# A change to a kernel

A Trainium2 kernel in raw Bass. Each change is traced through the code before it is run; then its result is given, and at the end why.

## The inputs

From the reference program:

~~~python
kernel_name = 'mk_metaformer_d1_conv_nchw768_r4_6ead0f'
~~~

The reference program's inputs, by name, type and shape:

~~~text
x: float32 [8, 192, 16, 16]
L0_conv_Wq: float32 [192, 192]
L0_conv_Wk: float32 [192, 192]
L0_conv_Wv: float32 [192, 192]
L0_conv_Wo_w: float32 [192, 192]
L0_conv_Wo_b: float32 [192]
L0_conv_rel_pos_bias: float32 [12, 225]
L0_conv_rel_coords: int32 [64, 64]
L0_ffn_Ws: float32 [192, 9]
L0_ffn_bs: float32 [9]
L0_ffn_W1: float32 [9, 192, 768]
L0_ffn_b1: float32 [9, 768]
L0_ffn_W2: float32 [9, 768, 192]
L0_ffn_b2: float32 [9, 192]
~~~

## The kernel

This version passes the check below. Parts that the changes do not touch are left out, as marked.

~~~python
from contextlib import ExitStack
import concourse.bass as bass
from concourse import mybir
F32 = mybir.dt.float32
F16 = mybir.dt.float16
I32 = mybir.dt.int32
U32 = mybir.dt.uint32
ALU = mybir.AluOpType
ACT = mybir.ActivationFunctionType
AX = mybir.AxisListType.X
B, C, IMG = 8, 192, 16
WS, NH = 8, 12
HD = C // NH
L = WS * WS
T = 128
NT = B * IMG * IMG // T
TPI = IMG * IMG // T
CH = 96
NE, FF = 9, 768
NF = FF // 128
NR = (NT * T + (NE - 1) * (T - 1)) // T
TBL = (2 * WS - 1) ** 2
TH = (TBL + 1) // 2
HG = 4
RG = HG * HD
GW = HG * L
HEAD_GROUPS = (0, 2, 1)
NP = NH // 2
PAIRS = [g * HG // 2 + n for g in HEAD_GROUPS for n in range(HG // 2)]
VW = HD + 1
PASSES = ((0, 0), (0, 1), (1, 0))
SF = 64.0
S_SCALE = 1.0 / float(HD) ** 0.5
LC = C - 128
TAIL = 128 - LC
HW = C + LC
XW = HW + C + TAIL
ONE = HW + C
KB = LC + 2
ER = 32
HI, MIX, BIAS, LO = range(4)
X_HI, X_MIX, X_LO, X_BIAS = range(4)
PACKED = ((HI, X_HI, 128), (LO, X_HI, 128), (HI, X_LO, 128), (MIX, X_MIX, 128), (BIAS, X_BIAS, KB))
def packed_transposes(pe, bank, rows, ident16):
    for block in range(4):
        mm = pe.transpose(bank[:, block, :], rows[:, block * 128:(block + 1) * 128], ident16[:, :])
    return mm
def to_windows(ap):
    return ap.rearrange("p (w i j) -> p i w j", w=2, j=WS)
def to_raster(ap):
    return ap.rearrange("p (i w j) -> p w i j", w=2, j=WS)
def build(nc, x, Wq, Wk, Wv, Wo_w, Wo_b, rpb, rel, Ws, bs, W1, b1, W2, b2, out):
    xs = nc.dram_tensor("sorted_tokens", ((NR + NT) * T, XW), F16, kind="Internal").ap()
    ys = nc.dram_tensor("sorted_outputs", (NR * T, C), F32, kind="Internal").ap()
    b1_rows = nc.dram_tensor("b1_rows", (2, NE, FF), F16, kind="Internal").ap()
    bias_by_head = nc.dram_tensor("bias_by_head", (NH, L, L), F32, kind="Internal").ap()
    with ExitStack() as whole:
        def sbw(name, shape, dt):
            return whole.enter_context(nc.sbuf_tensor(name, shape, dt))
        def sem(name):
            return whole.enter_context(nc.semaphore(name))
# ... lines 62 to 69 left out
        w2s = sbw("w2s", [128, NE, 2, NF, C], F16)
        x2 = sbw("x2", [128, NT, C], F32)
        xhl = sbw("xhl", [128, NT, XW], F16)
        xhT = sbw("xhT", [128, NT, 4, T], F16)
# ... lines 74 to 86 left out
def attention(nc, g):
    (ident, ident16, ones16, w1s, w2s,  x2, xhl, xhT, lg, tri, ltm, eio, kio, jio, xs) = (
        g[n] for n in ("ident", "ident16", "ones16", "w1s", "w2s", "x2", "xhl", "xhT",
                       "lg", "tri", "ltm", "eio", "kio", "jio", "xs"))
    b2s, pid, w1stage, w2stage = (g[n] for n in ("b2s", "pid", "w1stage", "w2stage"))
# ... lines 92 to 95 left out
    VB = 4
    XI = 2
    HOT_E, WATT_E = NE - 6, NE - 2
    SB = 3
    HP = 32
    LG = L // 4
    with ExitStack() as ctx:
        def sb(name, shape, dt):
            return ctx.enter_context(nc.sbuf_tensor(name, shape, dt))
        def pb(name, cols, dt=F32):
            return ctx.enter_context(nc.psum_tensor(name, [128, cols], dt))
        def sem(name):
            return ctx.enter_context(nc.semaphore(name))
        xin = sb("xin", [CH, XI, 2, IMG * IMG], F32)
        xn = sb("xn", [128, C], F32)
        xnT = sb("xnT", [CH, 2, 2, T], F32)
        q = sb("q", [128, 2, 2, T], F32)
# ... lines 113 to 118 left out
        oT = sb("oT", [CH + 1, 2, T], F32)
        xhf = sb("xhf", [128, C], F32)
        bias = sb("bias", [128, NH * L], F32)
        wT = sb("wT", [CH, 2, 3 * C], F32)
        woT = sb("woT", [CH + 1, 2, C], F32)
        ws16 = sb("ws16", [128, 4, NE], F16)
        mask8 = sb("mask8", [128, 2 * HG], F32)
        mask = sb("mask", [128, HG], F32)
        tab16 = sb("tab16", [TH, 2, 2, HP], F16)
        minus_row = sb("minus_row", [128, 1], F32)
        stat = sb("stat", [128, 2, 2, 6], F32)
        mv = sb("mv", [128, 2, 2, 2], F32)
        rstd = sb("rstd", [128, 2, 2], F32)
        minus_half = sb("minus_half", [128, 1], F32)
        mx = sb("mx", [128, 2, NH], F32)
        rden = sb("rden", [128, NH], F32)
        zeros = xhT[:, NT - 2:, :, :].rearrange("p t b n -> p (t b n)")[:, 0:FF]
        HL = L // 2
        idx = [xhl[:, :, :].rearrange("p t c -> p (t c)")[:, 0:2 * HL * L].bitcast(I32),
            x2[:, :, :].rearrange("p t c -> p (t c)")[:, NT * C - HL * L:NT * C].bitcast(I32)]
        room = xhT[:, :, :, :].rearrange("p t b n -> p (t b n)").bitcast(F32)
        tab = room[0:NH, 0:2 * TH]
        wsr = room[:, 256:256 + 3 * NE].rearrange("p (b e) -> p b e", b=3)
        b2stage = room[:, 512:512 + C]
        b1stage = room[0:NE, 1024:1024 + FF]
# ... lines 144 to 198 left out
        rstd1a = sem("rstd1a")
        rstd1 = sem("rstd1")
        xn_ready = sem("xn_ready")
        xnT_mm = sem("xnT_mm")
        xnT_ready = sem("xnT_ready")
        qk_mm = sem("qk_mm")
# ... lines 205 to 224 left out
        rstd2a = sem("rstd2a")
        rstd2 = sem("rstd2")
        xh_ready = sem("xh_ready")
        xh_hi = sem("xh_hi")
        xh_lo = sem("xh_lo")
        xhT_mm = sem("xhT_mm")
        xhT_ready = sem("xhT_ready")
        lg_mm = sem("lg_mm")
        lg_kept = sem("lg_kept")
        PE_PROGRAM = (("x_to_tokens", 0), ("project_values", 1), ("weights_to_keys_1", 4),
                      ("output_projection", 5), ("xh_to_channels", 7), ("project", 1), ("scores", 2),
                      ("attend", 4), ("logits", 7), ("normed_to_channels", 0),
                      ("weights_to_keys_0", 3), ("attended_to_channels", 4))
        ACT_PROGRAM = (("keep_x", 0), ("keep_attendedT", 5), ("keep_values_0", 1), ("split", 0),
                       ("keep_queries", 1), ("keep_xhT", 7), ("exponentials", 3), ("xh_high", 6), ("split", 0),
                       ("keep_normedT", 0), ("weightsT_0", 3))
        DVE_PROGRAM = (("statistics_1", 0), ("keep_values_1", 1), ("weightsT_1", 4),
                       ("residual", 5), ("split", 0), ("xh", 6), ("normed", 0), ("head_blocks", 1), ("add_bias", 2),
                       ("normalise", 4), ("keep_logits", 7), ("row_max", 2), ("split", 0))
        POOL_PROGRAM = (("rstd_1", 0), ("softmax_shift", 3), ("split", 0), ("rstd_2", 5), ("xh_low", 6),
                        ("split", 0))
        STEPS = NT + 1 + max(lag for program in (PE_PROGRAM, ACT_PROGRAM, DVE_PROGRAM, POOL_PROGRAM)
                             for _, lag in program)
        QUARTERS = 4 * (NE - 1)
        FIRST_SPLIT = 2
        STEPS = max(STEPS, FIRST_SPLIT + QUARTERS // 2)
        BIAS_BANKS = (p_s[:, 0:512], p_s[:, 512:1024])
        def values(h):
            return p_v[h * L:(h + 1) * L, 0:C].rearrange("p (w n d) -> p w n d", w=2, n=NP)
        def score_cols(place):
            return slice(place * GW, (place + 1) * GW)
        def stages(step, program, functions, split):
            by_name = {f.__name__: f for f in functions}
            quarter = 2 * (step - FIRST_SPLIT)
            for name, lag in program:
                if name == "split":
                    if 0 <= quarter < QUARTERS:
                        split(quarter // 4, (0, 2, 1, 3)[quarter % 4])
                        quarter += 1
                elif 0 <= step - lag < NT:
                    by_name[name](step - lag)
        def ahead(stage, t, other):
            names = [name for name, _ in PE_PROGRAM]
            lags = dict(PE_PROGRAM)
            n = t + lags[stage] - lags[other] + (names.index(other) < names.index(stage))
            return max(0, min(n, NT))
        block = ctx.enter_context(nc.Block())
        @block.sync
        def _(sp):
            def packed(stage, weights, loaded):
                sp.dma_start(stage[:, HI, :], weights[0:128]).then_inc(loaded, 16)
                for half in range(2):
                    sp.dma_start(stage[half * LC:(half + 1) * LC, MIX, :], weights[128:C]).then_inc(loaded, 16)
            def image(b):
                if b >= XI:
                    sp.wait_ge(xT_mm, TPI * (b - XI + 1))
                sp.dma_start(xin[:, b % XI, :, :],
                             x[b].rearrange("(k c) i j -> c k (i j)", k=2)).then_inc(x_loaded[b % XI], 16)
            def bias_to_queries():
                sp.wait_ge(bias_kept, 2)
                for j in range(4):
                    sp.dma_start(bias_by_head[:, j * LG:(j + 1) * LG, :].rearrange("h l m -> h (l m)"),
                                 bias_rows[HP * j:HP * j + NH, :, :].rearrange("h b c -> h (b c)")
                                 ).then_inc(bias_stored, 16)
                sp.wait_ge(bias_stored, 16 * 4)
                for w in range(2):
                    sp.dma_start(bias[w * L:(w + 1) * L, :].rearrange("l (h m) -> l h m", h=NH),
                                 bias_by_head.rearrange("h l m -> l h m")).then_inc(bias_ready, 16)
# ... lines 293 to 309 left out
            sp.wait_ge(consts0, 7)
            sp.dma_start(w1s[LC:128, :, BIAS, :], zeros[LC:128, :].unsqueeze(1).to_broadcast([128 - LC, NE, FF])
                         ).then_inc(w1_zeroed, 16)
            for e in range(NE):
# ... lines 314 to 341 left out
        def _(pool):
# ... lines 343 to 362 left out
            pool.wait_ge(consts0, 13)
            pool.tensor_tensor(mask[:, :], mask8[:, 0:HG], mask8[:, HG:2 * HG], ALU.add).then_inc(consts0, 1)
            pool.iota(minus_row[:, :], [[0, 1]], base=0, channel_multiplier=-1,
                      allow_small_or_imprecise_dtypes=True).then_inc(consts0, 1)
# ... lines 367 to 370 left out
            pool.iota(jio[:, :], [[1, NR]], base=0, channel_multiplier=0,
                      allow_small_or_imprecise_dtypes=True).then_inc(consts0, 1)
            pool.iota(pid[:, :], [[0, 1]], base=0, channel_multiplier=1,
                      allow_small_or_imprecise_dtypes=True).then_inc(consts0, 1)
            pool.memset(ltm[:, :, 0:1], 0.0).then_inc(consts0, 1)
            pool.wait_ge(consts0, 19)
            pool.memset(ones16[:, :], 1.0).then_inc(consts, 1)
            def softmax_shift(t):
                pool.wait_ge(s_max, t + 1)
                s = sc[:, t % SB, :].rearrange("p (h m) -> p h m", h=NH)
                pool.tensor_tensor(s, s, mx[:, t % 2, :].unsqueeze(2).to_broadcast([128, NH, L]),
                                   ALU.subtract).then_inc(s_sub, 1)
            def inverse_deviation(t, ln, eps, ready, shifted, done):
                r = rstd[:, ln, t % 2:t % 2 + 1]
                pool.wait_ge(ready, t + 1)
                pool.tensor_scalar(r, mv[:, ln, t % 2, 1:2], eps, None, ALU.add).then_inc(shifted, 1)
                pool.wait_ge(shifted, t + 1)
                pool.tensor_tensor(r, r, minus_half[:, :], ALU.pow).then_inc(done, 1)
            def rstd_1(t):
                if t >= 2:
                    pool.wait_ge(xn_ready, t - 1)
                inverse_deviation(t, 0, 1e-6, mv1, rstd1a, rstd1)
            def rstd_2(t):
                if t >= 2:
                    pool.wait_ge(xh_ready, t - 1)
                inverse_deviation(t, 1, 1e-5, mv2, rstd2a, rstd2)
            def xh_low(t):
                pool.wait_ge(xh_hi, t + 1)
                pool.tensor_tensor(xhl[:, t, HW:HW + C], xhf[:, :], xhl[:, t, 0:C], ALU.subtract
                                   ).then_inc(xh_lo, 1)
            def split_low(e, k):
                if k < 2:
                    pool.wait_ge(w1_scaled, 2 * e + k + 1)
                    c = slice(k * FF // 2, (k + 1) * FF // 2)
                    pool.tensor_tensor(w1s[:, e, LO, c], w1stage[:, HI, c], w1s[:, e, HI, c], ALU.subtract
                                       ).then_inc(w1_lo, 1)
            for step in range(STEPS):
                if step == 4:
                    pool.dma_start(xs[0:NR * T, :].rearrange("(j p) c -> p j c", p=T),
                                   zeros[:, 0:XW].unsqueeze(1).to_broadcast([128, NR, XW])).then_inc(xs_zeroed, 16)
                stages(step, POOL_PROGRAM, (rstd_1, softmax_shift, rstd_2, xh_low), split_low)
        @block.scalar
        def _(act):
            for i in range(2):
                act.dma_start(idx[i], rel.rearrange("l m -> (l m)")[i * HL * L:(i + 1) * HL * L].unsqueeze(0)
                              .to_broadcast([128, HL * L])).then_inc(idx_loaded[i], 16)
            def keep_weights():
                for m, bank in enumerate((p_qk, p_v, p_t[0], p_t[1])):
                    act.wait_ge(wt_mm, m + 1)
                    by_half = bank[0:CH, 0:2 * C].rearrange("p (k o) -> p k o", k=2)
                    if m == 1:
                        act.activation(wT[:, :, C:C + RG], by_half[:, :, 128:C], ACT.Copy)
                        act.activation(wT[:, :, C + RG:2 * C], by_half[:, :, 0:128], ACT.Copy).then_inc(wt_kept, 1)
                    else:
                        act.activation(wT[:, :, m * C:(m + 1) * C] if m < 3 else woT[0:CH, :, :], by_half, ACT.Copy
                                       ).then_inc(wt_kept, 1)
            def keep_table():
                act.wait_ge(tab_mm, 1)
                act.activation(tab16[:, :, 0, 0:NH], p_s[0:TH, 0:2 * NH].rearrange("p (k h) -> p k h", k=2), ACT.Copy
                               ).then_inc(small_hi, 1)
            def small_weights():
                act.wait_ge(small_loaded, 16 * 10)
                act.activation(ws16[:, HI:BIAS + 1, :], wsr[:, :, :], ACT.Copy, scale=SF).then_inc(small_hi, 1)
                act.activation(b2s[:, :], b2stage[:, :], ACT.Copy, scale=SF).then_inc(small_hi, 1)
                act.activation(b1hl[:, 0, :], b1stage, ACT.Copy, scale=SF).then_inc(small_hi, 1)
            def away_from_row():
                act.wait_ge(consts, 1)
                for i in range(2):
                    act.wait_ge(idx_loaded[i], 16)
                    act.activation(away[:, i, :], idx[i], ACT.Identity, bias=minus_row[:, 0:1]
                                   ).then_inc(away_ready, 1)
            def keep_bias():
                act.wait_ge(bias_mm, 1)
                for b, bank in enumerate(BIAS_BANKS):
                    act.activation(bias_rows[:, b, :], bank, ACT.Copy).then_inc(bias_kept, 1)
            def keep_x(t):
                act.wait_ge(xT_mm, t + 1)
                act.activation(x2[:, t, :], p_x[:, 0:C], ACT.Copy).then_inc(x_kept, 1)
            def keep_normedT(t):
                act.wait_ge(xnT_mm, t + 1)
                if t >= 2:
                    act.wait_ge(qk_mm, t - 1)
                    act.wait_ge(v_mm, t - 1)
                act.activation(xnT[:, t % 2, :, :], p_n[0:CH, 0:2 * T].rearrange("p (k n) -> p k n", k=2),
                               ACT.Copy).then_inc(xnT_ready, 1)
            def keep_queries(t):
                act.wait_ge(qk_mm, t + 1)
                if t >= 2:
                    act.wait_ge(s_mm, t - 1)
                act.activation(q[:, t % 2, :, :], p_qk[:, 0:2 * T].rearrange("p (c n) -> p c n", c=2), ACT.Copy
                               ).then_inc(q_kept, 1)
                if t == 0:
                    keep_bias()
            def keep_values_0(t):
                act.wait_ge(v_mm, t + 1)
                if t >= VB:
                    act.wait_ge(pv_mm, t - VB + 1)
                if t == 0:
                    act.wait_ge(dve_consts, 11)
                act.activation(v2[0:L, t % VB, :, :, 0, 0:HD], values(0), ACT.Copy).then_inc(v_kept[0], 1)
            def exponentials(t):
                act.wait_ge(s_sub, t + 1)
                act.activation(sc[:, t % SB, :], sc[:, t % SB, :], ACT.Exp).then_inc(p_ready, 1)
            def weightsT_0(t):
                act.wait_ge(pT_mm[0], t + 1)
                if t >= 2:
                    act.wait_ge(pv_mm, t - 1)
                act.activation(pT[:, t % 2, 0:3, :], p_t[0][:, 0:3 * T].rearrange("p (n q) -> p n q", n=3), ACT.Copy
                               ).then_inc(pT_kept[0], 1)
            def keep_attendedT(t):
                act.wait_ge(oT_mm, t + 1)
                if t >= 1:
                    act.wait_ge(wo_mm, t)
                act.activation(oT[0:CH, :, :], p_n[0:CH, 0:2 * T].rearrange("p (k n) -> p k n", k=2),
                               ACT.Copy).then_inc(oT_ready, 1)
            def xh_high(t):
                act.wait_ge(xh_ready, t + 1)
                act.activation(xhl[:, t, C:HW], xhf[:, 128:C], ACT.Copy)
                act.activation(xhl[:, t, 0:C], xhf[:, :], ACT.Copy).then_inc(xh_hi, 1)
            def keep_xhT(t):
                act.wait_ge(xhT_mm, t + 1)
                if t == B1_TILE:
                    act.wait_ge(b1_stored, 16 * 2)
                if t == NT - 2:
                    act.wait_ge(xs_zeroed, 16)
                    act.wait_ge(w1_zeroed, 16)
                act.activation(xhT[:, t, :, :], p_n[:, 0:2 * T].bitcast(F16).rearrange("p (b n) -> p b n", b=4),
                               ACT.Copy).then_inc(xhT_ready, 1)
# ... lines 499 to 514 left out
            away_from_row()
            for step in range(STEPS):
                if step == 1:
                    keep_weights()
                    keep_table()
                if step == 3:
                    small_weights()
                stages(step, ACT_PROGRAM, (keep_x, keep_normedT, keep_queries, keep_values_0, exponentials, weightsT_0,
                                           keep_attendedT, xh_high, keep_xhT), split_high)
        @block.vector
        def _(dve):
# ... lines 526 to 530 left out
            def more_constants():
                dve.memset(v2[:, 2:VB, :, :, :, :], 0.0).then_inc(dve_consts, 1)
                dve.memset(oT[CH:CH + 1, 0, :], 1.0).then_inc(dve_consts, 1)
                dve.wait_ge(dve_consts, 7)
                for h in range(2):
                    for w in range(2):
                        dve.memset(v2[64 * h:64 * h + 64, :, w, :, h, HD], 1.0).then_inc(dve_consts, 1)
            def tails():
                dve.wait_ge(away_ready, 2)
                dve.memset(xhl[:, :, ONE:XW], 0.0).then_inc(tails_ready, 1)
                dve.wait_ge(tails_ready, 1)
                dve.memset(xhl[:, :, ONE:ONE + 2], 1.0).then_inc(tails_ready, 1)
            def table_low():
                dve.wait_ge(small_hi, 1)
                dve.tensor_tensor(tab16[:, :, 1, 0:NH], p_s[0:TH, 0:2 * NH].rearrange("p (k h) -> p k h", k=2),
                                  tab16[:, :, 0, 0:NH], ALU.subtract).then_inc(small_lo, 1)
            def small_weights():
                dve.wait_ge(small_hi, 4)
                dve.wait_ge(consts, 1)
                for lo, src, hi in (
                        (ws16[:, LO, :], wsr[:, HI, :], ws16[:, HI, :]),
                        (ws16[LC:128, MIX, :], wsr[LC:128, MIX, :], ws16[LC:128, MIX, :]),
                        (ws16[LC:LC + 1, BIAS, :], wsr[LC:LC + 1, BIAS, :], ws16[LC:LC + 1, BIAS, :]),
                        (b2s[ER:2 * ER, :], b2stage[ER:2 * ER, :], b2s[ER:2 * ER, :]),
                        (b1hl[:, 1, :], b1stage, b1hl[:, 0, :])):
                    dve.scalar_tensor_tensor(out=lo, in0=src, scalar=SF, in1=hi, op0=ALU.mult,
                                             op1=ALU.subtract).then_inc(small_lo, 1)
                dve.tensor_scalar(pid[ER:2 * ER, :], pid[ER:2 * ER, :], float(-ER), None, ALU.add)
            def one_hots():
                for i in range(2):
                    dve.wait_ge(away_ready, i + 1)
                    for k in range(2):
                        dve.tensor_scalar(hot[:, k, i * HL:(i + 1) * HL, :].rearrange("p l m -> p (l m)"),
                                          away[0:TH, i, :], float(k * TH), None, ALU.is_equal).then_inc(hot_ready, 1)
            def normed(t):
                dve.wait_ge(rstd1, t + 1)
                if t >= 1:
                    dve.wait_ge(xnT_mm, t)
                dve.scalar_tensor_tensor(out=xn[:, :], in0=x2[:, t, :], scalar=mv[:, 0, t % 2, 0:1],
                                         in1=rstd[:, 0, t % 2:t % 2 + 1].to_broadcast([128, C]),
                                         op0=ALU.subtract, op1=ALU.mult).then_inc(xn_ready, 1)
            def statistics_1(t):
                dve.wait_ge(x_kept, t + 1)
                dve.bn_stats(stat[:, 0, t % 2, :], x2[:, t, :]).then_inc(stat1, 1)
                dve.wait_ge(stat1, t + 1)
                dve.bn_aggr(mv[:, 0, t % 2, :], stat[:, 0, t % 2, :]).then_inc(mv1, 1)
            def head_blocks(t):
                dve.wait_ge(qk_mm, t + 1)
                dve.wait_ge(q_kept, t + 1)
                if t >= 2:
                    dve.wait_ge(s_mm, t - 1)
                for dst, keys in ((ka, p_qk[:, 2 * T:3 * T]), (kc, p_qk[RG:2 * RG, T:2 * T])):
                    rows = 128 if dst is ka else RG
                    shape = [rows, 2, HG, L]
                    blk = dve.tensor_tensor(
                        dst[:, t % 2, :, :, :],
                        keys.rearrange("p (w m) -> p w m", w=2).unsqueeze(2).to_broadcast(shape),
                        mask[128 - rows:128, :].unsqueeze(1).unsqueeze(3).to_broadcast(shape), ALU.mult)
                blk.then_inc(kbd_ready, 1)
            def keep_values_1(t):
                dve.wait_ge(v_mm, t + 1)
                if t == 0:
                    dve.wait_ge(dve_consts, 11)
                if t >= VB:
                    dve.wait_ge(pv_mm, t - VB + 1)
                dve.tensor_copy(v2[L:2 * L, t % VB, :, :, 1, 0:HD], values(1)).then_inc(v_kept[1], 1)
            def add_bias(t):
                if t == 0:
                    dve.wait_ge(bias_ready, 16 * 2)
                dve.wait_ge(s_mm, t + 1)
                if t >= SB:
                    dve.wait_ge(pT_mm[0], t - SB + 1)
                    dve.wait_ge(pT_mm[1], t - SB + 1)
                dve.scalar_tensor_tensor(out=sc[:, t % SB, :], in0=p_s[:, 0:NH * L], scalar=S_SCALE,
                                         in1=bias[:, :], op0=ALU.mult, op1=ALU.add).then_inc(s_biased, 1)
            def row_max(t):
                dve.wait_ge(s_biased, t + 1)
                if t >= 2:
                    dve.wait_ge(s_sub, t - 1)
                dve.tensor_reduce(mx[:, t % 2, :], sc[:, t % SB, :].rearrange("p (h m) -> p h m", h=NH), AX, ALU.max
                                  ).then_inc(s_max, 1)
            def weightsT_1(t):
                dve.wait_ge(pT_mm[1], t + 1)
                if t >= 2:
                    dve.wait_ge(pv_mm, t - 1)
                dve.tensor_copy(pT[:, t % 2, 3:6, :], p_t[1][:, 0:3 * T].rearrange("p (n q) -> p n q", n=3)
                                ).then_inc(pT_kept[1], 1)
            def normalise(t):
                dve.wait_ge(pv_mm, t + 1)
                heads = p_v[:, 0:NH * VW].rearrange("p (h d) -> p h d", h=NH)
                if t >= 1:
                    dve.wait_ge(o_norm, t)
                dve.reciprocal(rden[:, :], heads[:, :, HD]).then_inc(rden_ready, 1)
                dve.wait_ge(rden_ready, t + 1)
                if t >= 1:
                    dve.wait_ge(oT_mm, t)
                dve.tensor_tensor(on[:, :].rearrange("p (h d) -> p h d", h=NH), heads[:, :, 0:HD],
                                  rden[:, :].unsqueeze(2).to_broadcast([128, NH, HD]), ALU.mult).then_inc(o_norm, 1)
            def residual(t):
                dve.wait_ge(wo_mm, t + 1)
                dve.scalar_tensor_tensor(out=x2[:, t, :], in0=p_x[:, 0:C], scalar=1.0, in1=x2[:, t, :],
                                         op0=ALU.mult, op1=ALU.add).then_inc(x2_ready, 1)
                dve.wait_ge(x2_ready, t + 1)
                dve.bn_stats(stat[:, 1, t % 2, :], x2[:, t, :]).then_inc(stat2, 1)
                dve.wait_ge(stat2, t + 1)
                dve.bn_aggr(mv[:, 1, t % 2, :], stat[:, 1, t % 2, :]).then_inc(mv2, 1)
            def xh(t):
                dve.wait_ge(rstd2, t + 1)
                if t >= 1:
                    dve.wait_ge(xh_hi, t)
                    dve.wait_ge(xh_lo, t)
                dve.scalar_tensor_tensor(out=xhf[:, :], in0=x2[:, t, :], scalar=mv[:, 1, t % 2, 0:1],
                                         in1=rstd[:, 1, t % 2:t % 2 + 1].to_broadcast([128, C]),
                                         op0=ALU.subtract, op1=ALU.mult).then_inc(xh_ready, 1)
            def split_low(e, k):
                if k < 2:
                    dve.wait_ge(w1_hi, 2 * e + k + 1)
                    c = slice(k * FF // 2, (k + 1) * FF // 2)
                    mix = w1s[LC:128, e, MIX, c]
                    dve.scalar_tensor_tensor(out=mix, in0=w1stage[LC:128, MIX, c], scalar=SF, in1=mix, op0=ALU.mult,
                                             op1=ALU.subtract).then_inc(w1_mix_lo, 1)
                else:
                    r = slice((k - 2) * NF // 2, (k - 1) * NF // 2)
                    dve.wait_ge(w2_hi, 2 * e + k - 1)
                    dve.scalar_tensor_tensor(out=w2s[:, e, 1, r, :], in0=w2stage[:, r, :], scalar=SF,
                                             in1=w2s[:, e, 0, r, :], op0=ALU.mult, op1=ALU.subtract
                                             ).then_inc(w2_lo, 1)
            def keep_logits(t):
                dve.wait_ge(lg_mm, t + 1)
                dve.tensor_scalar(lg[:, t, :], p_x[:, 0:NE], 1.0 / SF, None, ALU.mult).then_inc(lg_kept, 1)
            one_hots()
            for step in range(STEPS):
                if step == 1:
                    table_low()
                    more_constants()
                    tails()
                if step == 3:
                    small_weights()
                stages(step, DVE_PROGRAM, (statistics_1, normed, head_blocks, keep_values_1, add_bias, row_max,
                                           weightsT_1, normalise, residual, xh, keep_logits), split_low)
        @block.tensor
        def _(pe):
            pe.wait_ge(consts, 1)
            def transpose_weights():
                pe.wait_ge(watt_loaded, 16 * 4)
                for m, bank in enumerate((p_qk, p_v, p_t[0], p_t[1])):
                    for k in range(2):
                        for r in range(2):
                            mm = pe.transpose(bank[0:CH, k * C + r * CH:k * C + (r + 1) * CH],
                                              watt[:, m, r, k * CH:(k + 1) * CH], ident[0:CH, 0:CH])
                    mm.then_inc(wt_mm, 1)
                pe.wait_ge(tab_loaded, 16 * 3)
# ... lines 683 to 699 left out
            def bank_read(stage, t, readers):
                for other, read, per_tile in readers:
                    n = ahead(stage, t, other)
                    if n >= 1:
                        pe.wait_ge(read, per_tile * n)
            def x_to_tokens(t):
                b = t // TPI
                pe.wait_ge(x_loaded[b % XI], 16 * (b // XI + 1))
                bank_read("x_to_tokens", t, P_X_READ)
                for k in range(2):
                    cols = xin[:, b % XI, k, (t % TPI) * T:(t % TPI + 1) * T]
                    mm = pe.transpose(p_x[:, k * CH:(k + 1) * CH], cols, ident[0:CH, 0:CH])
                mm.then_inc(xT_mm, 1)
            def normed_to_channels(t):
                pe.wait_ge(xn_ready, t + 1)
                bank_read("normed_to_channels", t, P_N_READ)
                for k in range(2):
                    mm = pe.transpose(to_windows(p_n[0:CH, k * T:(k + 1) * T]), xn[:, k * CH:(k + 1) * CH],
                                      ident[:, :])
                mm.then_inc(xnT_mm, 1)
            def project(t):
                pe.wait_ge(xnT_ready, t + 1)
# ... lines 722 to 760 left out
            def weights_to_keys(t, h):
                pe.wait_ge(p_ready, t + 1)
                if t >= 1:
                    pe.wait_ge(pT_kept[h], t)
                for n in range(3):
                    pair = 3 * h + n
                    mm = pe.transpose(p_t[h][:, n * T:(n + 1) * T],
                                      sc[:, t % SB, pair * 2 * L:(pair + 1) * 2 * L], ident[:, :])
                mm.then_inc(pT_mm[h], 1)
            def weights_to_keys_0(t):
                weights_to_keys(t, 0)
            def weights_to_keys_1(t):
                weights_to_keys(t, 1)
            def attend(t):
                for h in range(2):
                    pe.wait_ge(pT_kept[h], t + 1)
                    pe.wait_ge(v_kept[h], t + 1)
                bank_read("attend", t, P_V_READ)
                for n, pair in enumerate(PAIRS):
                    for w in range(2):
                        mm = pe.matmul(p_v[w * L:(w + 1) * L, pair * 2 * VW:(pair + 1) * 2 * VW],
                                       pT[:, t % 2, n, w * L:(w + 1) * L], v2[:, t % VB, w, pair, :, :],
                                       start=True, stop=True)
                mm.then_inc(pv_mm, 1)
            def attended_to_channels(t):
                pe.wait_ge(o_norm, t + 1)
                bank_read("attended_to_channels", t, P_N_READ)
                for k in range(2):
                    mm = pe.transpose(to_raster(p_n[0:CH, k * T:(k + 1) * T]), on[:, k * CH:(k + 1) * CH],
                                      ident[:, :])
                mm.then_inc(oT_mm, 1)
            def output_projection(t):
                pe.wait_ge(oT_ready, t + 1)
                bank_read("output_projection", t, P_X_READ)
                for k in range(2):
                    mm = pe.matmul(p_x[:, 0:C], oT[0:CH + 1 - k, k, :], woT[0:CH + 1 - k, k, :],
                                   start=(k == 0), stop=(k == 1))
                mm.then_inc(wo_mm, 1)
            def xh_to_channels(t):
                pe.wait_ge(xh_lo, t + 1)
                bank_read("xh_to_channels", t, P_N_READ)
                if t == 0:
                    pe.wait_ge(tails_ready, 2)
                bank = p_n[:, 0:2 * T].bitcast(F16).rearrange("p (b n) -> p b n", b=4)
                packed_transposes(pe, bank, xhl[:, t, :], ident16).then_inc(xhT_mm, 1)
            def logits(t):
                pe.wait_ge(xhT_ready, t + 1)
                bank_read("logits", t, P_X_READ)
                if t == 0:
                    pe.wait_ge(small_lo, 6)
                for n, (w, b, rows) in enumerate(PACKED):
                    mm = pe.matmul(p_x[:, 0:NE], xhT[0:rows, t, b, :], ws16[0:rows, w, :], start=(n == 0),
                                   stop=(n == len(PACKED) - 1))
                mm.then_inc(lg_mm, 1)
            P_X_READ = (("x_to_tokens", x_kept, 1), ("output_projection", x2_ready, 1), ("logits", lg_kept, 1))
            P_N_READ = (("normed_to_channels", xnT_ready, 1), ("attended_to_channels", oT_ready, 1),
                        ("xh_to_channels", xhT_ready, 1))
            P_V_READ = (("project_values", v_kept[0], 1), ("project_values", v_kept[1], 1), ("attend", o_norm, 1))
            for step in range(STEPS):
                if step == 1:
                    transpose_weights()
                stages(step, PE_PROGRAM, (x_to_tokens, normed_to_channels, project, project_values, scores,
                                          weights_to_keys_0, weights_to_keys_1, attend, attended_to_channels,
                                          output_projection, xh_to_channels, logits), None)
def experts(nc, g):
    (ident, ident16, ones16, w1s, w2s,  x2, xhl, xhT, lg, tri, ltm, eio, kio, jio, pmax, omp, slot, etile, xs,
     ys, out) = (
        g[n] for n in ("ident", "ident16", "ones16", "w1s", "w2s", "x2", "xhl", "xhT",
                       "lg", "tri", "ltm", "eio", "kio", "jio", "pmax", "omp", "slot", "etile", "xs", "ys", "out"))
    b2s, pid, w1stage, w2stage, row = (g[n] for n in ("b2s", "pid", "w1stage", "w2stage", "row"))
    HF = NF // 2
    YB, GB, FB = 4, 7, 4
    FIRST = NT // 2 + 1
    TILES = ([("common", t) for t in range(FIRST)] + [("routed", j) for j in range(NR)]
             + [("common", t) for t in range(FIRST, NT)])
    N = len(TILES)
    MIX_STEP = FIRST + NR + 3
    def common_at(t):
        return t if t < FIRST else t + NR
    def routed_at(j):
        return FIRST + j
    def next_routed(n):
        return TILES[n + 1][1] if n + 1 < N and TILES[n + 1][0] == "routed" else None
    def mixes(step):
        first = 3 * (step - MIX_STEP)
        if step < MIX_STEP or step > N:
            return range(0)
        return range(min(first, NT), NT if step == N else min(first + 3, NT))
    with ExitStack() as ctx:
        def sb(name, shape, dt):
            return ctx.enter_context(nc.sbuf_tensor(name, shape, dt))
        def pb(name):
            return ctx.enter_context(nc.psum_tensor(name, [128, 512], F32))
        def sem(name):
            return ctx.enter_context(nc.semaphore(name))
# ... lines 856 to 910 left out
        def _(pool):
            e = NE - 1
            def last_expert(half):
                c = slice(half * FF // 2, (half + 1) * FF // 2)
                r = slice(half * NF // 2, (half + 1) * NF // 2)
                pool.wait_ge(last_hi, 2 * half + 2)
                pool.tensor_tensor(w1s[:, e, LO, c], w1stage[:, HI, c], w1s[:, e, HI, c], ALU.subtract
                                   ).then_inc(last_lo, 1)
                pool.tensor_tensor(w2s[:, e, 1, r, :], w2stage[:, r, :], w2s[:, e, 0, r, :], ALU.subtract
                                   ).then_inc(last_lo, 1)
                pool.wait_ge(last_lo, 3 * half + 2)
                if half == 1:
                    pool.wait_ge(scattered, 16 * NT)
                mix = w1s[LC:128, e, MIX, c]
                pool.tensor_tensor(mix, w1stage[LC:128, MIX, c], mix, ALU.subtract).then_inc(last_lo, 1)
                pool.wait_ge(last_lo, 3 * half + 3)
            last_expert(0)
            pool.wait_ge(slots_ready, 1)
            for t in range(NT):
                pool.indirect_dma_start(out=xs, out_offset=bass.IndirectOffsetOnAxis(ap=slot[:, t:t + 1], axis=0),
                                        in_=xhl[:, t, :], in_offset=None
                                        ).then_inc(scattered, 16)
            last_expert(1)
            for i in range(YB):
                pool.wait_ge(y_stored[i], 16 * len(range(i, NR, YB)))
            pool.wait_ge(rows_ready, 1)
            for t in range(NT):
                if t >= GB:
                    pool.wait_ge(mixed, t - GB + 1)
                pool.indirect_dma_start(out=sel[:, t % GB, :], out_offset=None, in_=ys,
                                        in_offset=bass.IndirectOffsetOnAxis(ap=row[:, t:t + 1], axis=0)
                                        ).then_inc(gathered[t % GB], 16)
        @block.sync
        def _(sp):
            def load(j):
                if j >= YB:
                    sp.wait_ge(tokT_mm, j - YB + 1)
                sp.dma_start(tok[:, j % YB, :], xs[j * T:(j + 1) * T, :]).then_inc(tok_loaded[j % YB], 16)
            sp.wait_ge(scattered, 16 * NT)
            for j in range(YB):
                load(j)
            for j in range(NR):
                if j + YB < NR:
                    load(j + YB)
                sp.wait_ge(y_kept, routed_at(j) + 1)
                sp.dma_start(ys[j * T:(j + 1) * T, :], yo[:, j % YB, :]).then_inc(y_stored[j % YB], 16)
            for b in range(B):
                sp.wait_ge(fin_kept, TPI * (b + 1))
                sp.dma_start(out[b].rearrange("(k c) i j -> c k (i j)", k=2), outc[:, b % 2, :, :]
                             ).then_inc(out_stored[b % 2], 16)
            for i in range(2):
                sp.wait_ge(out_stored[i], 16 * B // 2)
        @block.scalar
        def _(act):
            def hidden(n):
                for h in range(2):
                    act.wait_ge(h_mm[h], n + 1)
                    if n >= 2:
                        act.wait_ge(h_lo[h], n - 1)
                        act.wait_ge(y_mm, n - 1)
                    act.activation(hp[:, n % 2, 0, HF * h:HF * h + HF, :],
                                   p_h[n % 2][h][:, 0:HF * T].rearrange("p (f t) -> p f t", f=HF), ACT.Gelu,
                                   scale=1.0 / SF).then_inc(h_hi[h], 1)
                    act.activation(hf[:, n % 2, h, :], p_h[n % 2][h][:, 0:HF * T], ACT.Gelu, scale=1.0 / SF
                                   ).then_inc(h_act[h], 1)
            def tokens(j):
                act.wait_ge(tokT_mm, j + 1)
                if j >= 2:
                    act.wait_ge(h_mm[1], routed_at(j - 2) + 1)
                act.activation(tokT[:, j % 2, :, :], p_k[:, 0:2 * T].bitcast(F16).rearrange("p (b n) -> p b n", b=4),
                               ACT.Copy).then_inc(tokT_ready, 1)
            def keep_result(t):
                b = t // TPI
                act.wait_ge(fin_mm, t + 1)
                if b >= 2 and t % TPI == 0:
                    act.wait_ge(out_stored[b % 2], 16 * (b // 2))
                act.activation(outc[:, b % 2, :, (t % TPI) * T:(t % TPI + 1) * T],
                               p_f[t % 2][0:CH, 0:2 * T].rearrange("p (k n) -> p k n", k=2), ACT.Copy
                               ).then_inc(fin_kept, 1)
            def last_expert(half):
                e = NE - 1
                c = slice(half * FF // 2, (half + 1) * FF // 2)
                act.activation(w1stage[:, :, c], w1stage[:, :, c], ACT.Copy, scale=SF).then_inc(last_scaled, 1)
                act.wait_ge(last_scaled, 2 * half + 1)
                act.activation(w1s[0:LC, e, BIAS, c], w1stage[0:LC, MIX, c], ACT.Copy)
                act.activation(w1s[:, e, HI:MIX + 1, c], w1stage[:, :, c], ACT.Copy).then_inc(last_hi, 1)
                r = slice(half * NF // 2, (half + 1) * NF // 2)
                act.activation(w2stage[:, r, :], w2stage[:, r, :], ACT.Copy, scale=SF).then_inc(last_scaled, 1)
                act.wait_ge(last_scaled, 2 * half + 2)
                act.activation(w2s[:, e, 0, r, :], w2stage[:, r, :], ACT.Copy).then_inc(last_hi, 1)
            act.wait_ge(ex_in, 1)
            act.activation(ex[:, :, :], ex[:, :, :], ACT.Exp).then_inc(ex_out, 1)
            for n in range(N + 2):
                j = next_routed(n)
                if j is not None:
                    tokens(j)
                if n == 0:
                    last_expert(0)
                if n < N:
                    hidden(n)
                if n == 2:
                    last_expert(1)
                for t in mixes(n - 1):
                    keep_result(t)
        @block.vector
        def _(dve):
# ... lines 1017 to 1019 left out
            def link(ins):
                links[0] += 1
                ins.then_inc(chain, 1)
                dve.wait_ge(chain, links[0])
            def by_expert(column):
                return column.unsqueeze(2).to_broadcast([128, NT, NE])
            def over_tiles(row):
                return row.unsqueeze(1).to_broadcast([128, NT, NE])
            top, total, expert, slotf = (r16[:, i, :] for i in range(4))
            def choose_experts():
                link(dve.tensor_reduce(top, lg[:, :, :], AX, ALU.max))
                link(dve.tensor_tensor(lg[:, :, :], lg[:, :, :], by_expert(top), ALU.subtract))
                dve.tensor_copy(ex[:, :, :], lg[:, :, :]).then_inc(ex_in, 1)
                link(dve.tensor_scalar(cand[:, :, :], lg[:, :, :], 0.0, float(NE), ALU.is_lt, ALU.mult))
                link(dve.tensor_tensor(cand[:, :, :], cand[:, :, :], over_tiles(eio[:, :]), ALU.add))
                link(dve.tensor_reduce(expert, cand[:, :, :], AX, ALU.min))
                dve.tensor_tensor(oh[:, :, :], over_tiles(eio[:, :]), by_expert(expert), ALU.is_equal
                                  ).then_inc(oh_ready, 1)
            def probabilities():
                dve.wait_ge(ex_out, 1)
                link(dve.tensor_reduce(total, ex[:, :, :], AX, ALU.add))
                link(dve.reciprocal(total, total))
                link(dve.scalar_tensor_tensor(out=pmax[:, :], in0=expert, scalar=0.0, in1=total, op0=ALU.is_gt,
                                              op1=ALU.mult))
                link(dve.tensor_scalar(omp[:, :], pmax[:, :], -1.0 / SF, 1.0 / SF, ALU.mult, ALU.add))
            count, tiles, first, end = (cnt[:, i, :] for i in range(4))
            def slots():
# ... lines 1047 to 1062 left out
                dve.tensor_copy(slot[:, :], slotf).then_inc(slots_ready, 1)
                dve.tensor_scalar(row[:, :], slotf, float(NR * T - 1), None, ALU.min).then_inc(rows_ready, 1)
            def tile_experts():
                chosen = [128, NR, NE - 1]
                passed = big[:, 0:NR * (NE - 1)].rearrange("p (j e) -> p j e", e=NE - 1)
                link(dve.tensor_tensor(passed, end[:, 1:NE].unsqueeze(1).to_broadcast(chosen),
                                       jio[:, :].unsqueeze(2).to_broadcast(chosen), ALU.is_le))
                link(dve.tensor_reduce(ejf[:, 0, :], passed, AX, ALU.add))
                link(dve.tensor_scalar(ejf[:, 1, :], ejf[:, 0, :], 1.0, float(NE - 1), ALU.add, ALU.min))
                link(dve.tensor_copy(etile[:, :], ejf[0:1, 1, :]))
                dve.tensor_scalar(ohe[:, :], ejf[:, 1, :], pid[:, 0:1], None, ALU.is_equal).then_inc(ohe_ready, 1)
            def weights_1(j):
                e = dve.value_load(etile[0:1, j:j + 1], min_val=0, max_val=NE - 1)
                if j == 0:
                    dve.wait_ge(last_lo, 6)
                if j >= 2:
                    dve.wait_ge(h_mm[1], routed_at(j - 2) + 1)
                dve.tensor_copy(w1d[:, j % 2, :, :], w1s[:, e, :, :]).then_inc(w1_copied, 1)
                return e
            def weights_2(j, e):
                if j >= 2:
                    dve.wait_ge(y_mm, routed_at(j - 2) + 1)
                dve.tensor_copy(w2d[:, j % 2, :, :, :], w2s[:, e, :, :, :]).then_inc(w2_copied, 1)
            def hidden_lo(n):
                for h in range(2):
                    dve.wait_ge(h_act[h], n + 1)
                    if n >= 2:
                        dve.wait_ge(y_mm, n - 1)
                    dve.tensor_tensor(hp[:, n % 2, 1, HF * h:HF * h + HF, :],
                                      hf[:, n % 2, h, :].rearrange("p (f t) -> p f t", f=HF),
                                      hp[:, n % 2, 0, HF * h:HF * h + HF, :], ALU.subtract).then_inc(h_lo[h], 1)
            def keep_y(n):
                kind, i = TILES[n]
                dve.wait_ge(y_mm, n + 1)
                if kind == "common":
                    dve.scalar_tensor_tensor(out=x2[:, i, :], in0=p_y[n % 2][:, 0:C], scalar=omp[:, i:i + 1],
                                             in1=x2[:, i, :], op0=ALU.mult, op1=ALU.add).then_inc(y_kept, 1)
                else:
                    if i >= YB:
# ... lines 1102 to 1104 left out
            def mix(t):
                dve.wait_ge(gathered[t % GB], 16 * (t // GB + 1))
                dve.wait_ge(y_kept, common_at(t) + 1)
                if t >= FB:
                    dve.wait_ge(fin_mm, t - FB + 1)
                dve.scalar_tensor_tensor(out=fin[:, t % FB, :], in0=sel[:, t % GB, :], scalar=pmax[:, t:t + 1],
                                         in1=x2[:, t, :], op0=ALU.mult, op1=ALU.add).then_inc(mixed, 1)
            choose_experts()
            probabilities()
# ... lines 1114 to 1132 left out
            def tokens(j):
                pe.wait_ge(tok_loaded[j % YB], 16 * (j // YB + 1))
                if j >= 1:
                    pe.wait_ge(tokT_ready, j)
                bank = p_k[:, 0:2 * T].bitcast(F16).rearrange("p (b n) -> p b n", b=4)
                packed_transposes(pe, bank, tok[:, j % YB, :], ident16).then_inc(tokT_mm, 1)
# ... lines 1139 to 1178 left out
            def ranks():
                pe.wait_ge(oh_ready, 1)
                flat = oh[:, :, :].rearrange("p t e -> p (t e)")
                pe.matmul(p_k[:, 0:NT * NE], tri[:, :], flat, start=True, stop=False, skip_group_check=True)
                for d in range(1, NT):
                    pe.matmul(p_k[:, d * NE:NT * NE], ones16[:, :], flat[:, 0:(NT - d) * NE], start=False,
                              stop=(d == NT - 1), skip_group_check=True)
                for t in range(NT):
                    mm = pe.matmul(p_f[0][:, 0:NE], ones16[:, :], oh[:, t, :], start=(t == 0), stop=(t == NT - 1))
                mm.then_inc(rank_mm, 1)
            def result_to_channels(t):
                pe.wait_ge(mixed, t + 1)
                if t >= 2:
                    pe.wait_ge(fin_kept, t - 1)
                elif t == 1:
                    pe.wait_ge(tokT_ready, NR)
                for k in range(2):
                    mm = pe.transpose(p_f[t % 2][0:CH, k * T:(k + 1) * T], fin[:, t % FB, k * CH:(k + 1) * CH],
                                      ident[:, :])
                mm.then_inc(fin_mm, 1)
# ... lines 1199 to 1213 left out
_INS = ['x', 'L0_conv_Wq', 'L0_conv_Wk', 'L0_conv_Wv', 'L0_conv_Wo_w', 'L0_conv_Wo_b', 'L0_conv_rel_pos_bias',
        'L0_conv_rel_coords', 'L0_ffn_Ws', 'L0_ffn_bs', 'L0_ffn_W1', 'L0_ffn_b1', 'L0_ffn_W2', 'L0_ffn_b2']
_OUTS = [((B, C, IMG, IMG), 'float32')]
def kernel(**inputs):
# ... lines 1218 to 1223 left out
    for name in _INS:
        a = _np.ascontiguousarray(inputs[name])
        arrays[f"in_{name}_dram"] = a
        args.append(nc.dram_tensor(f"in_{name}_dram", a.shape, _mybir.dt.from_np(a.dtype), kind="ExternalInput").ap())
    for i, (shape, dtype) in enumerate(_OUTS):
        dt = _mybir.dt.from_np(_np.dtype(dtype))
        args.append(nc.dram_tensor(f"out_{i}_dram", shape, dt, kind="ExternalOutput").ap())
# ... lines 1231 to 1235 left out
~~~

## The check

Each version is built for the chip and then run in the instruction-level simulator with its race detector on. The run must end, and the outputs must be finite and agree with the reference within bounds. A version can fail by a data race, a semaphore race, a deadlock, NaN or inf, wrong values, a read of memory that it has not written, or a refusal by the build. The simulator fills memory that was never written with NaN and refuses most reads of bytes that still belong to an earlier tile.

## Change 1, to the kernel above

~~~diff
--- before.py
+++ after.py
@@ -128,6 +128,7 @@
         minus_row = sb("minus_row", [128, 1], F32)
         stat = sb("stat", [128, 2, 2, 6], F32)
         mv = sb("mv", [128, 2, 2, 2], F32)
+        minus_mean = sb("minus_mean", [128, 2, 2], F32)
         rstd = sb("rstd", [128, 2, 2], F32)
         minus_half = sb("minus_half", [128, 1], F32)
         mx = sb("mx", [128, 2, NH], F32)
@@ -239,7 +240,7 @@
                        ("keep_queries", 1), ("keep_xhT", 7), ("exponentials", 3), ("xh_high", 6), ("split", 0),
                        ("keep_normedT", 0), ("weightsT_0", 3))
         DVE_PROGRAM = (("statistics_1", 0), ("keep_values_1", 1), ("weightsT_1", 4),
-                       ("residual", 5), ("split", 0), ("xh", 6), ("normed", 0), ("head_blocks", 1), ("add_bias", 2),
+                       ("residual", 5), ("split", 0), ("head_blocks", 1), ("add_bias", 2),
                        ("normalise", 4), ("keep_logits", 7), ("row_max", 2), ("split", 0))
         POOL_PROGRAM = (("rstd_1", 0), ("softmax_shift", 3), ("split", 0), ("rstd_2", 5), ("xh_low", 6),
                         ("split", 0))
@@ -380,20 +381,30 @@
                 s = sc[:, t % SB, :].rearrange("p (h m) -> p h m", h=NH)
                 pool.tensor_tensor(s, s, mx[:, t % 2, :].unsqueeze(2).to_broadcast([128, NH, L]),
                                    ALU.subtract).then_inc(s_sub, 1)
+            def normed(out, t, ln):
+                return pool.tensor_scalar(out[:, :], x2[:, t, :], minus_mean[:, ln, t % 2:t % 2 + 1],
+                                          rstd[:, ln, t % 2:t % 2 + 1], ALU.add, ALU.mult)
             def inverse_deviation(t, ln, eps, ready, shifted, done):
                 r = rstd[:, ln, t % 2:t % 2 + 1]
                 pool.wait_ge(ready, t + 1)
                 pool.tensor_scalar(r, mv[:, ln, t % 2, 1:2], eps, None, ALU.add).then_inc(shifted, 1)
-                pool.wait_ge(shifted, t + 1)
+                pool.tensor_scalar(minus_mean[:, ln, t % 2:t % 2 + 1], mv[:, ln, t % 2, 0:1], -1.0, None, ALU.mult
+                                   ).then_inc(shifted, 1)
+                pool.wait_ge(shifted, 2 * t + 2)
                 pool.tensor_tensor(r, r, minus_half[:, :], ALU.pow).then_inc(done, 1)
             def rstd_1(t):
-                if t >= 2:
-                    pool.wait_ge(xn_ready, t - 1)
                 inverse_deviation(t, 0, 1e-6, mv1, rstd1a, rstd1)
+                pool.wait_ge(rstd1, t + 1)
+                if t >= 1:
+                    pool.wait_ge(xnT_mm, t)
+                normed(xn, t, 0).then_inc(xn_ready, 1)
             def rstd_2(t):
-                if t >= 2:
-                    pool.wait_ge(xh_ready, t - 1)
                 inverse_deviation(t, 1, 1e-5, mv2, rstd2a, rstd2)
+                pool.wait_ge(rstd2, t + 1)
+                if t >= 1:
+                    pool.wait_ge(xh_hi, t)
+                    pool.wait_ge(xh_lo, t)
+                normed(xhf, t, 1).then_inc(xh_ready, 1)
             def xh_low(t):
                 pool.wait_ge(xh_hi, t + 1)
                 pool.tensor_tensor(xhl[:, t, HW:HW + C], xhf[:, :], xhl[:, t, 0:C], ALU.subtract
@@ -562,15 +573,10 @@
                     for k in range(2):
                         dve.tensor_scalar(hot[:, k, i * HL:(i + 1) * HL, :].rearrange("p l m -> p (l m)"),
                                           away[0:TH, i, :], float(k * TH), None, ALU.is_equal).then_inc(hot_ready, 1)
-            def normed(t):
-                dve.wait_ge(rstd1, t + 1)
-                if t >= 1:
-                    dve.wait_ge(xnT_mm, t)
-                dve.scalar_tensor_tensor(out=xn[:, :], in0=x2[:, t, :], scalar=mv[:, 0, t % 2, 0:1],
-                                         in1=rstd[:, 0, t % 2:t % 2 + 1].to_broadcast([128, C]),
-                                         op0=ALU.subtract, op1=ALU.mult).then_inc(xn_ready, 1)
             def statistics_1(t):
                 dve.wait_ge(x_kept, t + 1)
+                if t >= 2:
+                    dve.wait_ge(xn_ready, t - 1)
                 dve.bn_stats(stat[:, 0, t % 2, :], x2[:, t, :]).then_inc(stat1, 1)
                 dve.wait_ge(stat1, t + 1)
                 dve.bn_aggr(mv[:, 0, t % 2, :], stat[:, 0, t % 2, :]).then_inc(mv1, 1)
@@ -631,17 +637,11 @@
                 dve.scalar_tensor_tensor(out=x2[:, t, :], in0=p_x[:, 0:C], scalar=1.0, in1=x2[:, t, :],
                                          op0=ALU.mult, op1=ALU.add).then_inc(x2_ready, 1)
                 dve.wait_ge(x2_ready, t + 1)
+                if t >= 2:
+                    dve.wait_ge(xh_ready, t - 1)
                 dve.bn_stats(stat[:, 1, t % 2, :], x2[:, t, :]).then_inc(stat2, 1)
                 dve.wait_ge(stat2, t + 1)
                 dve.bn_aggr(mv[:, 1, t % 2, :], stat[:, 1, t % 2, :]).then_inc(mv2, 1)
-            def xh(t):
-                dve.wait_ge(rstd2, t + 1)
-                if t >= 1:
-                    dve.wait_ge(xh_hi, t)
-                    dve.wait_ge(xh_lo, t)
-                dve.scalar_tensor_tensor(out=xhf[:, :], in0=x2[:, t, :], scalar=mv[:, 1, t % 2, 0:1],
-                                         in1=rstd[:, 1, t % 2:t % 2 + 1].to_broadcast([128, C]),
-                                         op0=ALU.subtract, op1=ALU.mult).then_inc(xh_ready, 1)
             def split_low(e, k):
                 if k < 2:
                     dve.wait_ge(w1_hi, 2 * e + k + 1)
@@ -666,8 +666,8 @@
                     tails()
                 if step == 3:
                     small_weights()
-                stages(step, DVE_PROGRAM, (statistics_1, normed, head_blocks, keep_values_1, add_bias, row_max,
-                                           weightsT_1, normalise, residual, xh, keep_logits), split_low)
+                stages(step, DVE_PROGRAM, (statistics_1, head_blocks, keep_values_1, add_bias, row_max,
+                                           weightsT_1, normalise, residual, keep_logits), split_low)
         @block.tensor
         def _(pe):
             pe.wait_ge(consts, 1)
~~~

### Trace

1. The hunks, in order.
 - `minus_mean` is a new SBUF tile [128, 2, 2] F32, 16 bytes per partition.
 - `DVE_PROGRAM` loses `("xh", 6)` and `("normed", 0)`.
 - Pool gains `normed(out, t, ln)`, reading `x2`, `minus_mean` and `rstd`, and writing `xn` or `xhf`. `inverse_deviation` writes `minus_mean` and waits `2 * t + 2` on `shifted`.
 - `rstd_1` drops its `xn_ready` wait, waits on `rstd1` and `xnT_mm`, and increments `xn_ready`. `rstd_2` drops its `xh_ready` wait, waits on `rstd2`, `xh_hi` and `xh_lo`, and increments `xh_ready`.
 - DVE `normed` is removed, and `statistics_1` gains a wait on `xn_ready`.
 - `residual` gains a wait on `xh_ready`, and DVE `xh` is removed.
 - The DVE function tuple loses both names.

2. Names and step counts. `by_name[name]` looks up only names listed in a program. DVE no longer lists `normed` or `xh`, and its tuple no longer holds them. Pool's `normed` is called directly and is in no program. NT = 8*256/128 = 16. The largest lag is still 7 in `PE_PROGRAM`, and `QUARTERS` is 32, so STEPS = max(24, 18) = 24. No lookup fails. Growth of 16 bytes is small and the total cannot be formed.

3. Operands of the new Pool instructions. `x2`, `minus_mean`, `rstd`, `xn` and `xhf` are all SBUF, so the rule that GpSimd cannot touch PSUM is not met. The two scalars are [128, 1] and both F32. The arithmetic (x + (-mean)) * rstd equals the old (x - mean) * rstd. The formula is right.

4. Does the `shifted` count still work? For t = 0 the two tensor_scalars bring `rstd1a` to 2, and the wait is `2 * 0 + 2` = 2. For t = 7 the count is 16 and the wait 16; for t = 15 it is 32 and 32. The next tile's increments are issued only after the present wait, so only this pair can meet it. That wait also covers `minus_mean` before `normed` reads it, and `pool.wait_ge(rstd1, t + 1)` covers the result of `pow`. The printed lines show no other use of `rstd1a` or `rstd2a`.

5. Can slot t % 2 of `rstd`, `mv` or `minus_mean` be overwritten while Pool still reads it for tile t-2? Take t = 2. The old Pool wait is gone, but DVE `statistics_1(2)` now has `dve.wait_ge(xn_ready, t - 1)`, i.e. 1, ahead of `bn_aggr`, whose `mv1` must reach 3 before Pool rewrites slot 0. At t = 15 the wait is `xn_ready` >= 14, covering tile 13. For LayerNorm 2, `residual(2)` waits for `xh_ready` >= 1 before its `bn_aggr` and `mv2`. So the removed waits are replaced transitively.

6. Is `x2[:, t, :]` settled when Pool reads it? For `xn`, `statistics_1(t)` waits for `x_kept` >= t + 1 before `mv1`, which Pool waits for. For `xhf`, `residual` waits for `x2_ready` >= t + 1 before `mv2`. The overwrite of `x2` in `residual(t)` follows `wo_mm`, which lies behind the transpose of `xn(t)` and so behind `xn_ready`. No unordered pair appears.

7. Does `rstd_1` stall Pool? At step t it waits for `mv1` >= t + 1, produced by `statistics_1(t)`, the first DVE entry of step t. It then waits for `xnT_mm` >= t, from `normed_to_channels(t-1)` on PE in step t - 1. The PE items ahead of that one, such as `xh_to_channels(t-8)` and `weights_to_keys_1(t-5)`, need Pool's `xh_low` and `softmax_shift` from step t - 2. At step 1 this is `xnT_mm` >= 1, met by PE's step 0. The bodies of `project`, `project_values` and `scores` are partly left out, but are not changed here. Nothing printed closes a cycle through this route.

8. The same question for `rstd_2`, which now carries
 `if t >= 1: pool.wait_ge(xh_hi, t); pool.wait_ge(xh_lo, t)`.
 The increment of `xh_lo` is in `xh_low`, `...ALU.subtract).then_inc(xh_lo, 1)`, and it is on Pool itself. The program is `("rstd_1", 0), ("softmax_shift", 3), ("split", 0), ("rstd_2", 5), ("xh_low", 6), ("split", 0)`.
 - Step 5: `rstd_2(0)` has t = 0, so neither wait is issued. It writes `xhf` and `xh_ready` becomes 1. `xh_low` would take tile -1 and is skipped.
 - Step 6: `rstd_1(6)` and `softmax_shift(3)` come first, then a `split` call. Then `rstd_2(1)` runs `inverse_deviation(1, ...)`, waits for `rstd2` >= 2, `xh_hi` >= 1 and `xh_lo` >= 1.
 - `xh_low(0)`, the first instruction to increment `xh_lo`, is the next entry of the same step 6, behind `rstd_2(1)` in the same Pool stream.

9. Could `xh_lo` reach 1 by another way? In the printed lines only `xh_low` increments it, and PE's `xh_to_channels` only waits on it. `xh_hi` does reach 1: ACT's `xh_high(0)` at its step 6 waits for `xh_ready` >= 1, which `rstd_2(0)` gave. So `xh_hi` is satisfied and `xh_lo` stays at 0. Pool's sequencer holds at that wait, and the later subtraction is never issued. In the old code the wait sat in DVE `xh(t)` at lag 6, where Pool could go on to `xh_low(t-1)`; moving it to Pool at lag 5, before `xh_low` at lag 6, makes the engine wait on its own later work.

10. What the others do then. PE's `xh_to_channels(0)` at step 7 waits for `xh_lo` >= 1 and stops. DVE stops for want of later Pool results, such as `s_sub` and `xn_ready`. ACT stops at a later `s_sub` or `xh_ready`. Nobody can release Pool.

11. Does any fault come before Pool's step 6? The zeroing DMA at step 4 is unchanged. `xn` reuse is guarded by `xnT_mm`. `xhf` has been written only once, by tile 0, and is read by `xh_high(0)` after `xh_ready`. No earlier race, illegal operand or unwritten read was found.

12. Weighing: the self-wait on `xh_lo` depends on no timing and is met on every schedule at `rstd_2(1)`. The forecast is a deadlock, with Pool stopped at `xh_lo` >= 1 in step 6.

Verdict before the run: it deadlocks (chance of passing: 2 in 100).

### Result

The version deadlocked.

~~~text
DeadlockException: Deadlock detected!
simulate(): machine quiescent with 10 timeline(s) still parked — deadlock:
  Core 0: PL waits for an instruction of its own.
  Core 0: PL is stuck at I-309 (TensorScalarPtr, kernel.py:385): xh_lo (Sem172) is 0 and must be >= 1. PL I-311 (TensorTensor, kernel.py:410) would add 1, but comes 1 instruction after this wait, on the same engine; 15 more instructions would add to it.
  Core 0: ACT is stuck at I-746 (EventSemaphore, just before kernel.py:471): qk_mm (Sem144) is 6 and must be >= 7. PE I-2215 (Matmult, kernel.py:729) would add 1, but comes 12 instructions after I-2201, where PE is stuck; 9 more instructions would add to it.
  Core 0: PE is stuck at I-2201 (EventSemaphore, just before kernel.py:46): xh_lo (Sem172) is 0 and must be >= 1. PL I-311 (TensorTensor, kernel.py:410) would add 1, but comes 1 instruction after I-309, where PL is stuck; 15 more instructions would add to it.
  Core 0: DVE is stuck at I-1309 (EventSemaphore, just before kernel.py:591): qk_mm (Sem144) is 6 and must be >= 7. PE I-2215 (Matmult, kernel.py:729) would add 1, but comes 12 instructions after I-2201, where PE is stuck; 9 more instructions would add to it.
  Core 0: SP is stuck at I-120 (Ev
~~~

## Trying a fix

Steps 8 and 9 found this fault: I-309 is the scaling in `rstd_2(1)`, parked on `xh_lo` 0 of 1, and I-311 is `xh_low(0)`, one instruction behind on PL. Placing `xh_low` ahead of `rstd_2` keeps the needed guard of `xhf`.

~~~diff
--- before.py
+++ after.py
@@ -243,5 +243,5 @@
                        ("residual", 5), ("split", 0), ("head_blocks", 1), ("add_bias", 2),
                        ("normalise", 4), ("keep_logits", 7), ("row_max", 2), ("split", 0))
-        POOL_PROGRAM = (("rstd_1", 0), ("softmax_shift", 3), ("split", 0), ("rstd_2", 5), ("xh_low", 6),
+        POOL_PROGRAM = (("rstd_1", 0), ("softmax_shift", 3), ("split", 0), ("xh_low", 6), ("rstd_2", 5),
                         ("split", 0))
         STEPS = NT + 1 + max(lag for program in (PE_PROGRAM, ACT_PROGRAM, DVE_PROGRAM, POOL_PROGRAM)
~~~

At step 6 `xh_low(0)` now precedes `rstd_2(1)`. It needs `xh_hi` from `xh_high(0)`, whose `xh_ready` came from step 5 and whose preceding `exponentials(3)` needs `softmax_shift(3)`, still earlier on Pool. `xhf` keeps tile t until both readers finish. No lag, count or space changes. The risk is a second cycle through left-out bodies such as `split_high`, or a race behind the first stop; both seem unlikely. Chance of passing: 90 in 100.

The patched version passed the check.

The run confirms that the swap removes the cycle and that no race or wrong value lay behind it; the left-out bodies, on which the forecast only guessed, raised no fault. The patched version was not run on a chip. The patch cures the fault and keeps the whole change. It gives up one overlap: `inverse_deviation` in `rstd_2(t)` can no longer run before `xh_low(t-1)` has met its wait on `xh_hi`.

## Why change 1 failed

The deciding rule comes from the code: an engine takes its stages in the order of its program, so a wait that only its own later stage can meet is never met. The Trainium skill's page on debugging hangs names an unsatisfiable set of semaphore waits as a cause of hangs. Before the change the wait stood in DVE's `xh(t)`, so Pool was free to run `xh_low(t-1)`. A chip would hang as well (not run).

The trace in hindsight. The forecast was right. Step 8 decided it by the order of `rstd_2(1)` and `xh_low(0)`, and step 9 by finding no other printed increment of `xh_lo`.

Step 10 is false on two engines: "DVE stops for want of later Pool results, such as `s_sub` and `xn_ready`" and "ACT stops at a later `s_sub` or `xh_ready`". Both stop at `qk_mm`, which is 6 and must be 7, because PE halts at `xh_to_channels(0)`, before `project(6)`. Its claim about PE holds.

Steps 6 and 7 leaned in part on left-out bodies such as `project`; the patched version meets no fault there. The trace named no second fault, and none showed.

To carry over. When work and its buffer-reuse waits move to another engine, check whether that engine itself makes the awaited increment. If it does, the increments that the wait needs must come ahead of the wait in that engine's own stream, whether in an earlier step or, as here, in an earlier stage of the same step.
